# A change to a kernel

A Trainium2 kernel in raw Bass. Each change is traced through the code before it is run; then its result is given, and at the end why.

## The inputs

From the reference program:

~~~python
kernel_name = 'mk_seq_preln_d1_jaxref_r8_a8cc95'
~~~

The reference program's inputs, by name, type and shape:

~~~text
L0_attn_x: float32 [1, 2048, 256]
L0_attn_w_qkv: float32 [384, 256]
L0_attn_w_proj: float32 [256, 256]
L0_attn_q_gain: float32 [16]
L0_ffn_w_router: float32 [256, 8]
L0_ffn_w1: float32 [8, 256, 176]
L0_ffn_w2: float32 [8, 176, 256]
L0_ffn_w3: float32 [8, 256, 176]
L0_ffn_ws1: float32 [256, 352]
L0_ffn_ws2: float32 [352, 256]
L0_ffn_ws3: float32 [256, 352]
~~~

## The kernel

This version passes the check below. Parts that the changes do not touch are left out, as marked.

~~~python
from contextlib import ExitStack
import numpy as np
import concourse.bass as bass
from concourse import mybir
ALU = mybir.AluOpType
ACT = mybir.ActivationFunctionType
AX = mybir.AxisListType.X
F32 = mybir.dt.float32
F32R = mybir.dt.float32r
BF16 = mybir.dt.bfloat16
I32 = mybir.dt.int32
P = 128
T = 2048
D = 256
KD = D // P
NT = T // P
CH = 512
TPC = CH // P
NC = T // CH
NH, NKV, HD = 16, 4, 16
HPG = NH // NKV
QKV = (NH + 2 * NKV) * HD
HS = HPG + 1
SLOT = 64
KR = 3 * HD + 2
PAIRS = HPG // 2
VW = 32
GROUP = 128
E, F, FS = 8, 176, 352
FI = P // E
ME = F // FI
M_TILES = ME + -(-FS // P)
FALL = E * F + FS
RMS_EPS = 1.1920929e-07
LN_EPS = 1e-05
SCALE = HD ** -0.5
SMALL_STEPS = 11
EXP_LOW, EXP_HIGH = -80.0, 70.0
NPB = 4
NSB = 3
LAG = 2
UNITS = [(j, kt) for j in range(NC) for kt in range(TPC * (j + 1))]
NU = len(UNITS)
LAST_OF = [max(u for u, (c, _) in enumerate(UNITS) if c == j) for j in range(NC)]
RPC = 3
ROUNDS = RPC * NC
PIECES = [("up", w, k, part) for w in range(2) for k in range(KD) for part in range(3)]
UP_PIECES = len(PIECES)
PIECES += [("down", m0, m1) for m0, m1 in ((0, 3), (3, 6), (6, 9), (9, ME), (ME, M_TILES))]
PIECE_COLS = 3 * D
NST = 2
NEXT_ROUNDS = {26 + r: [("round", 1, r)] for r in range(ROUNDS - 2)}
NEXT_ROUNDS[NU - 1] = [("round", 1, r) for r in (ROUNDS - 2, ROUNDS - 1)]
FIRST_GROUP = {
    0: [("round", 0, 3)], 1: [("round", 0, 4), ("round", 0, 5)], 4: [("out", 0, 0)],
    8: [("round", 0, 6), ("round", 0, 7)], 9: [("round", 0, 8)], 12: [("out", 0, 1)],
    15: [("round", 0, 9)], 16: [("round", 0, 10)], 17: [("round", 0, 11)], 24: [("out", 0, 2)],
    **{31 + r: [("round", 1, r)] for r in range(ROUNDS - 4)},
    NU - 1: [("round", 1, r) for r in range(ROUNDS - 4, ROUNDS)],
}
MID_GROUP = {1: [("out", 1, 3)], 4: [("out", 0, 0)], 12: [("out", 0, 1)], 24: [("out", 0, 2)], **NEXT_ROUNDS}
LAST_GROUP = {
    1: [("out", 1, 3)], 4: [("out", 0, 0)], 9: [("weights",)], 12: [("out", 0, 1)],
    16: [("step", 0)], 18: [("step", 1)], 20: [("step", 2)], 21: [("step", 3)], 24: [("out", 0, 2)],
    28: [("step", 4)], 30: [("step", 5)], 32: [("step", 6)], 34: [("step", 7)], 36: [("step", 8)],
    NU - 1: [("out", 0, 3)],
}
STEPS = 9
STEP_AT = {2: 0, 4: 1, 5: 2, 6: 3, 9: 4, 10: 5, 11: 6, 13: 7, 14: 8}
def uses(schedule):
    return sum(len(v) for v in schedule.values())
X_FIRST = RPC
X_MID = X_FIRST + uses(FIRST_GROUP)
X_LAST = X_MID + (NKV - 2) * uses(MID_GROUP)
X_FFN = X_LAST + uses(LAST_GROUP)
LOW_PIECES = {3: range(0, 2), 11: range(2, 8), 23: range(8, 15), NU - 1: range(15, len(PIECES))}
def tile_rows(m):
    return P if m < M_TILES - 1 else FALL - (M_TILES - 1) * P
def first_col(u):
    j, kt = UNITS[u]
    return max(0, kt - TPC * j) * P
def on_diagonal(u):
    j, kt = UNITS[u]
    return kt >= TPC * j
def build(nc, x, w_qkv, w_proj, q_gain, w_router, w1, w2, w3, ws1, ws2, ws3, rope_cos, rope_sin, out):
    x_t = x.rearrange("a (t p) d -> (a p) t d", p=P)
    out_t = out.rearrange("a (t p) d -> (a p) t d", p=P)
    with ExitStack() as ctx:
        def sb(name, shape, dt, where=ctx):
            return where.enter_context(nc.sbuf_tensor(name, shape, dt))
        def sem(name):
            return ctx.enter_context(nc.semaphore(name))
        ident = sb("ident", [P, P], F32)
        ident_b = sb("ident_b", [P, P], BF16)
        below = sb("below", [P, E, E], F32)
        spread = sb("spread", [E, P], F32)
        cos_sb = sb("cos_sb", [P, NT, HD], F32)
        sin_sb = sb("sin_sb", [P, NT, HD], F32)
        gain = sb("gain", [P, NH], F32)
        shift = sb("shift", [P, NH], F32)
        small_w = sb("small_w", [P, 3, NH], F32)
        shift_parts = sb("shift_parts", [P, NH, 2], F32)
        wqT = sb("wqT", [P, KD, QKV], F32R)
        wpT = sb("wpT", [P, KD, D], F32R)
        wr_f = sb("wr_f", [P, KD, E], F32)
        wr = sb("wr", [P, KD, 2, E], F32R)
        stats = sb("stats", [P, NT, 6], F32)
        y_scale = sb("y_scale", [P, NT], F32)
        mv = sb("mv", [P, NT, 2], F32)
        sm = sb("sm", [P, 5, NT * HS], F32)
        x_aff = sb("x_aff", [P, 2, NT], F32)
        y_sb = sb("y_sb", [P, NT, D], F32)
        v_sb = sb("v_sb", [P, NT, VW], F32)
        o_sb = sb("o_sb", [P, CH], F32)
        rec = sb("rec", [P, TPC, HPG], F32)
        attn = ExitStack()
        qT = sb("qT", [P, 2, PAIRS, T], F32R, attn)
        kT = sb("kT", [P, 2, T], F32R, attn)
        prob = sb("prob", [P, NPB, HPG, CH], F32, attn)
        attn.close()
        ffn = ExitStack()
        ys = sb("ys", [P, TPC, D], F32, ffn)
        yT_hi = sb("yT_hi", [P, KD, CH], F32R, ffn)
        yT_lo = sb("yT_lo", [P, KD, CH], F32R, ffn)
        res = sb("res", [P, TPC, D], F32, ffn)
        xT2_hi = sb("xT2_hi", [P, KD, CH], F32R, ffn)
        xT2_lo = sb("xT2_lo", [P, KD, CH], F32R, ffn)
        sil = sb("sil", [P, 2, CH], F32, ffn)
        silc = sb("silc", [P, 2, CH], F32, ffn)
        cmp_ = sb("cmp_", [P, 2, TPC, E, E], F32, ffn)
        combT = sb("combT", [E, CH], F32, ffn)
        xc_hi = sb("xc_hi", [P, KD, CH], F32R, ffn)
        hid = sb("hid", [P, 2, CH], F32, ffn)
        hid_hi = sb("hid_hi", [P, 2, CH], F32R, ffn)
        hid_lo = sb("hid_lo", [P, 2, CH], F32R, ffn)
        o_f = sb("o_f", [P, TPC, D], F32, ffn)
        ffn.close()
        sb("hold_attention", [P, 2 * PAIRS * T + 2 * T + NPB * HPG * CH], F32)
        prep = ExitStack()
        qkv = sb("qkv", [P, NT, QKV], F32, prep)
        over = ExitStack()
        x_sb = sb("x_sb", [P, NT, D], F32, over)
        over.close()
        stack = sb("stack", [P, NT, 2 * (PAIRS + 1), SLOT], F32, prep)
        wk_a = sb("wk_a", [P, NT, HS, HD], F32, prep)
        wk_b = sb("wk_b", [P, NT, HS, HD], F32, prep)
        wk_c = sb("wk_c", [P, NT, HS, HD], F32, prep)
        part1 = sb("part1", [P, QKV * D // P], BF16, prep)
        part2 = sb("part2", [P, QKV * D // P + QKV * D // P // GROUP], BF16, prep)
        xT_hi = sb("xT_hi", [P, 2, KD, CH], F32R, prep)
        xT_lo = sb("xT_lo", [P, 2, KD, CH], F32R, prep)
        tern = sb("tern", [P, 2, 3, D], BF16, prep)
        wload = sb("wload", [P, 2, 3, D], F32, prep)
        wb_proj = sb("wb_proj", [P, 2 * D], BF16, prep)
        prep.close()
        w1_hi = sb("w1_hi", [P, KD, FALL], F32R)
        w1_lo = sb("w1_lo", [P, KD, FALL], F32R)
        w3_hi = sb("w3_hi", [P, KD, FALL], F32R)
        w3_lo = sb("w3_lo", [P, KD, FALL], F32R)
        stage = sb("stage", [P, NST, PIECE_COLS], F32)
        w2_hi = sb("w2_hi", [P, M_TILES, D], F32R)
        w2_lo = sb("w2_lo", [P, M_TILES, D], F32R)
        xc_lo = sb("xc_lo", [P, KD, CH], F32R)
        sc = sb("sc", [P, 6, TPC, E], F32)
        comb_b = sb("comb_b", [P, CH], F32)
        ps = ctx.enter_context(nc.psum_tensor("ps", [P, 8, CH], F32))
        O_BANK, X_BANK = 6, 7
        xb = ps[:, X_BANK, :].bitcast(BF16)
        ld_w = [sem("ld_w_qkv"), sem("ld_w_proj")]
        ld_x = [sem(f"ld_x{c}") for c in range(NC)]
        ld_small = sem("ld_small")
        ld_stage = [sem(f"ld_stage{i}") for i in range(NST)]
        ld_res = sem("ld_res")
        st_out = sem("st_out")
        consts = sem("consts")
        small_done = sem("small_done")
        pool_passed = sem("pool_passed")
        dve_passed = sem("dve_passed")
        vseq = sem("vseq")
        wb_ready = sem("wb_ready")
        sign_ready = sem("sign_ready")
        tern_ready = sem("tern_ready")
        ternT = sem("ternT")
        wT_ready = sem("wT_ready")
        aff_ready = sem("aff_ready")
        xn_ready = sem("xn_ready")
        xT_psum = sem("xT_psum")
        xT_hi_ready = sem("xT_hi_ready")
        xT_lo_ready = sem("xT_lo_ready")
        qkv_psum = sem("qkv_psum")
        qkv_ready = sem("qkv_ready")
        stack_ready = sem("stack_ready")
        x_full = sem("x_full")
        x_free = sem("x_free")
        v_ready = sem("v_ready")
        s_ready = sem("s_ready")
        exp_done = sem("exp_done")
        mask_done = sem("mask_done")
        pv_done = sem("pv_done")
        o_copied = sem("o_copied")
        piece_hi = sem("piece_hi")
        piece_done = sem("piece_done")
        ys_ready = sem("ys_ready")
        yT_hi_ready = sem("yT_hi_ready")
        x2_ready = sem("x2_ready")
        xc_hi_ready = sem("xc_hi_ready")
        logit_ready = sem("logit_ready")
        score_ready = sem("score_ready")
        comb_ready = sem("comb_ready")
        in_hi_ready = sem("in_hi_ready")
        in_lo_ready = sem("in_lo_ready")
        h1_ready = sem("h1_ready")
        h3_ready = sem("h3_ready")
        silc_ready = sem("silc_ready")
        sil_ready = sem("sil_ready")
        hid_ready = sem("hid_ready")
        hid_hi_ready = sem("hid_hi_ready")
        hid_lo_ready = sem("hid_lo_ready")
        down_done = sem("down_done")
        of_ready = sem("of_ready")
        def filled(j, m):
            return M_TILES * j + m + 3
        def reusable(j, m):
            return M_TILES * j + m + 1
        def step_use(j, n):
            if isinstance(j, int) and j == 0:
                return X_LAST + [v for u in sorted(LAST_GROUP) for v in LAST_GROUP[u]].index(("step", n)) + 1
            return X_FFN + STEPS * (j - 1) + n + 1
        def line(ap):
            return ap.rearrange("p t h d -> p (t h d)")
        def weight_parts(n, size):
            wb = (part1[:], wb_proj[:])[n]
            mag = (line(wk_a[:]), wload[:, 0, :, :].rearrange("p r d -> p (r d)"))[n]
            sign = wload[:, n, :, :].rearrange("p r d -> p (r d)")
            return wb[:, 0:size], mag[:, 0:size], sign[:, 0:size]
        def piece_parts(n):
            buf = stage[:, n % NST, :]
            if PIECES[n][0] == "up":
                _, w, k, part = PIECES[n]
                hi, lo = ((w1_hi, w1_lo), (w3_hi, w3_lo))[w]
                if part == 2:
                    return [(buf[:, 0:FS], hi[:, k, E * F:FALL], lo[:, k, E * F:FALL])]
                he = E // 2
                at = lambda z: z[:, k, 0:E * F].rearrange("p (m e i) -> p m e i", e=E, i=FI)[
                    :, :, part * he:(part + 1) * he]
                return [(buf[:, 0:he * F].rearrange("p (e m i) -> p m e i", e=he, i=FI), at(hi), at(lo))]
            _, m0, m1 = PIECES[n]
            spans = [(P, m0, m1)] if m1 <= ME else [(P, m0, m1 - 1), (tile_rows(m1 - 1), m1 - 1, m1)]
            return [(buf[0:rows, (a - m0) * D:(b - m0) * D].rearrange("p (m d) -> p m d", d=D),
                     w2_hi[0:rows, a:b, :], w2_lo[0:rows, a:b, :]) for rows, a, b in spans]
        block = ctx.enter_context(nc.Block())
        @block.sync
        def _(sp):
            sp.sem_inc(st_out, 16)
            sp.dma_start(x_sb[:, 0:TPC, :], x_t[:, 0:TPC, :]).then_inc(ld_x[0], 16)
            sp.dma_start(wload[:, 0, :, :], w_qkv.rearrange("(r p) d -> p r d", p=P)).then_inc(ld_w[0], 16)
            for c in range(1, NC):
                sp.dma_start(x_sb[:, TPC * c:TPC * (c + 1), :], x_t[:, TPC * c:TPC * (c + 1), :]).then_inc(ld_x[c], 16)
            sp.dma_start(gain[:], q_gain.partition_broadcast(P)).then_inc(ld_small, 16)
            sp.dma_start(wr_f[:], w_router.rearrange("(k p) e -> p k e", p=P)).then_inc(ld_small, 16)
            sp.dma_start(cos_sb[:], rope_cos.rearrange("(t p) d -> p t d", p=P)).then_inc(ld_small, 16)
            sp.dma_start(sin_sb[:], rope_sin.rearrange("(t p) d -> p t d", p=P)).then_inc(ld_small, 16)
            sp.dma_start(wload[:, 1, 0:2, :], w_proj.rearrange("(r p) d -> p r d", p=P)).then_inc(ld_w[1], 16)
            sp.wait_ge(s_ready, 2 * NU * (NKV - 1))
            sp.dma_start(res[:], x_t[:, 0:TPC, :]).then_inc(ld_res, 16)
            sp.wait_ge(x_free, X_LAST)
            for n, piece in enumerate(PIECES):
                if n >= NST:
                    sp.wait_ge(piece_done, n - NST + 1)
                buf, done = stage[:, n % NST, :], ld_stage[n % NST]
                if piece[0] == "up":
                    _, w, k, part = piece
                    rows = slice(k * P, (k + 1) * P)
                    if part < 2:
                        e0, e1 = part * E // 2, (part + 1) * E // 2
                        sp.dma_start(buf[:, 0:(e1 - e0) * F].rearrange("p (e f) -> p e f", f=F),
# ... lines 277 to 289 left out
            def store(j):
                sp.wait_ge(of_ready, j + 2)
                sp.dma_start(out_t[:, bass.ds(j * TPC, TPC), :], o_f[:]).then_inc(st_out, 16)
# ... lines 293 to 299 left out
        def _(pool):
# ... lines 301 to 322 left out
            def small(ins):
                steps["n"] += 1
                ins.then_inc(small_done, 1)
                pool.wait_ge(small_done, steps["n"])
            G = nc.gpsimd
# ... lines 328 to 346 left out
            def mask(g, u):
                pool.wait_ge(exp_done, NSB + 2 * NU * g + 2 * (u + 1))
                pool.sem_inc(pool_passed, 1)
                c0 = first_col(u)
                t = prob[:, u % NPB, :, c0:c0 + P]
                nc.gpsimd.affine_select(out=t, in_=t, compare_op=ALU.is_ge, fill=0.0, base=0,
                                        pattern=[[0, HPG], [1, P]], channel_multiplier=-1).then_inc(mask_done, 1)
            def low_piece(n):
                pool.wait_ge(piece_hi, n + 1)
                for src, hi, lo in piece_parts(n):
                    ins = nc.gpsimd.tensor_tensor(lo, src, hi.bitcast(F32), ALU.subtract)
                ins.then_inc(piece_done, 1)
            with pool.Fori(0, NKV - 1) as g:
                for u in range(NU):
                    if on_diagonal(u):
                        mask(g, u)
            for u in range(NU):
                if on_diagonal(u):
                    mask(NKV - 1, u)
                for n in LOW_PIECES.get(u, ()):
                    low_piece(n)
            with pool.Fori(0, NC) as j:
# ... lines 369 to 376 left out
        def _(act):
            def normalise():
                act.wait_ge(aff_ready, 1)
                for t in range(TPC):
                    ins = nc.scalar.activation(x_sb[:, t, :], x_sb[:, t, :], ACT.Identity, bias=x_aff[:, 1, t:t + 1],
                                               scale=x_aff[:, 0, t:t + 1])
                ins.then_inc(xn_ready, 1)
            def high_part_x(c):
                act.wait_ge(xT_psum, c + 1)
                if c >= 2:
                    act.wait_ge(qkv_psum, TPC * (c - 1))
                nc.scalar.copy(xT_hi[:, c % 2], ps[:, 2 * (c % 2):2 * (c % 2) + 2, :]).then_inc(xT_hi_ready, 1)
            def take_qkv(c):
                for t in range(TPC * c, TPC * (c + 1)):
                    act.wait_ge(qkv_psum, t + 1)
                    nc.scalar.copy(qkv[:, t, :], ps[:, 4 + t % 3, 0:QKV]).then_inc(qkv_ready, 1)
            def magnitude_and_sign(n, size):
                wb, mag, sign = weight_parts(n, size)
                act.wait_ge(wb_ready, n + 1)
                nc.scalar.activation(mag, wb, ACT.Abs).then_inc(sign_ready, 1)
                nc.scalar.activation(sign, wb, ACT.Sign).then_inc(sign_ready, 1)
# ... lines 398 to 409 left out
            def exps(g, u):
                c0 = first_col(u)
                for hf in range(2):
                    n = 2 * u + hf
                    act.wait_ge(s_ready, 2 * NU * g + n + 1)
                    if hf == 0:
                        act.wait_ge(pv_done, NU * g + u + 1)
                    b = 2 * (n % NSB)
                    nc.scalar.activation(prob[:, u % NPB, 2 * hf:2 * hf + 2, c0:CH], ps[:, b:b + 2, c0:CH],
                                         ACT.Exp, scale=SCALE).then_inc(exp_done, 1)
            def high_part(n, j):
                act.wait_ge(x_full, step_use(j, n))
                if n < 2:
                    nc.scalar.copy(yT_hi[:, n % 2, :], ps[:, X_BANK, :]).then_inc(yT_hi_ready, 1)
                else:
                    if n == 4 and not (isinstance(j, int) and j == 0):
                        act.wait_ge(in_hi_ready, j)
                        act.wait_ge(in_lo_ready, j)
                    nc.scalar.copy(xc_hi[:, n % 2, :], ps[:, X_BANK, :]).then_inc(xc_hi_ready, 1)
            def step(n, j):
                if n in (0, 1, 4, 5):
                    high_part(n, j)
                if n == 6:
                    act.wait_ge(logit_ready, j + 1)
                    nc.scalar.activation(sc[:, 1], sc[:, 0], ACT.Exp, scale=-1.0).then_inc(score_ready, 1)
            with act.Fori(0, NKV - 1) as g:
                for u in range(NU):
                    exps(g, u)
            for u in range(NU):
                exps(NKV - 1, u)
                for kind, *args in LAST_GROUP.get(u - 2, ()):
                    if kind == "step":
                        step(args[0], 0)
            def hand_over(j):
                act.wait_ge(h3_ready, M_TILES * j + 1)
                act.wait_ge(xc_hi_ready, 2 * j + 2)
                nc.scalar.copy(xT2_hi[:], xc_hi[:].bitcast(F32)).then_inc(in_hi_ready, 1)
            def feed_forward(j, following):
                for m in range(M_TILES + 1):
# ... lines 449 to 453 left out
                    if m >= 1:
# ... lines 455 to 458 left out
                        nc.scalar.copy(hid_hi[0:r, q % 2, :], hid[0:r, q % 2, :]).then_inc(hid_hi_ready, 1)
                    if following and m in STEP_AT:
                        step(STEP_AT[m], j + 1)
                if following:
                    hand_over(j + 1)
            act.wait_ge(s_ready, 2 * NU * NKV)
            hand_over(0)
            act.wait_ge(pv_done, NPB + NU * NKV)
            with act.Fori(0, NC - 1) as j:
                feed_forward(j, True)
            feed_forward(NC - 1, False)
        @block.vector
        def _(dve):
            chain = {"n": 0, "base": 0}
            def link(ins):
                chain["n"] += 1
                ins.then_inc(vseq, 1)
                dve.wait_ge(vseq, chain["base"] + chain["n"])
            def looped(turn, per_turn):
                chain["before"] = chain["base"] + chain["n"]
                chain["base"], chain["n"] = chain["before"] + turn * per_turn, 0
            def loop_ends(turns, per_turn):
                assert chain["n"] == per_turn, (chain["n"], per_turn)
                chain["base"], chain["n"] = chain["before"] + turns * per_turn, 0
            V = nc.vector
            def rsqrt(n, src, mult, eps):
                a, i, y, t = (sm[:, q, 0:n] for q in (0, 1, 3, 2))
                link(V.tensor_scalar(a, src, mult, eps, ALU.mult, ALU.add))
                link(V.tensor_single_scalar(i.bitcast(I32), a.bitcast(I32), 1, ALU.logical_shift_right))
                link(V.tensor_scalar(y.bitcast(I32), i.bitcast(I32), -1.0, float(0x5f3759df), ALU.mult, ALU.add))
                for _ in range(3):
                    link(V.tensor_tensor(t, y, y, ALU.mult))
                    link(V.scalar_tensor_tensor(t, t, -0.5, a, ALU.mult, ALU.mult))
                    link(V.scalar_tensor_tensor(y, t, 1.5, y, ALU.add, ALU.mult))
                return y
            def round_weights(n, rows):
                dve.wait_ge(ld_w[n], 16)
                wb, _, _ = weight_parts(n, rows * D)
                V.tensor_copy(wb, wload[:, n, 0:rows, :].rearrange("p r d -> p (r d)")).then_inc(wb_ready, 1)
            def group_scales(n, rows):
                gr, size = rows * D // GROUP, rows * D
                _, mag, _ = weight_parts(n, size)
                scale_b = part2[:, size:size + gr]
                total, low, scale_f = sm[:, 0, 0:gr], sm[:, 2, 0:gr], sm[:, 1, 0:gr]
                dve.wait_ge(sign_ready, 2 * n + 1)
                link(V.tensor_reduce(total, mag.rearrange("p (g c) -> p g c", g=gr), AX, ALU.add))
                link(V.tensor_single_scalar(scale_b, total, 1.0 / GROUP, ALU.mult))
                link(V.tensor_single_scalar(scale_b, scale_b, FLOOR, ALU.max))
                V.tensor_copy(scale_f, scale_b)
                link(V.tensor_single_scalar(low, scale_b, 257.0 / 512.0, ALU.mult))
# ... lines 509 to 525 left out
            def statistics_x(c0, c1):
                for c in range(c0, c1):
                    dve.wait_ge(ld_x[c], 16)
                    for t in range(TPC * c, TPC * (c + 1)):
                        ins = V.bn_stats(stats[:, t, :], x_sb[:, t, :])
                link(ins)
            def affine_x(c0, c1):
                t0, t1 = TPC * c0, TPC * c1
                for t in range(t0, t1):
                    ins = V.bn_aggr(mv[:, t, :], stats[:, t, :])
                link(ins)
                rs = rsqrt(t1 - t0, mv[:, t0:t1, 1], 1.0, LN_EPS)
                V.tensor_copy(x_aff[:, 0, t0:t1], rs)
                ins = V.scalar_tensor_tensor(x_aff[:, 1, t0:t1], mv[:, t0:t1, 0], -1.0, rs, ALU.mult, ALU.mult)
                ins.then_inc(aff_ready, c1 - c0)
            def low_part_x(c):
                dve.wait_ge(xT_hi_ready, c + 1)
                b = 2 * (c % 2)
                V.tensor_tensor(xT_lo[:, c % 2], ps[:, b:b + 2, :], xT_hi[:, c % 2].bitcast(F32), ALU.subtract
                                ).then_inc(xT_lo_ready, 1)
# ... lines 546 to 569 left out
            def rotate(t0, t1):
                nt = t1 - t0
                a, b, c = wk_a[:, t0:t1], wk_b[:, t0:t1], wk_c[:, t0:t1]
                flat = lambda ap: ap.rearrange("p t h d -> p (t h d)")
                cos = cos_sb[:, t0:t1].unsqueeze(2).broadcast_to([P, nt, HS, HD])
                V.tensor_tensor(a, b, cos, ALU.mult)
                for to, frm in ((0, half), (half, 0)):
                    sin = sin_sb[:, t0:t1, to:to + half].unsqueeze(2).broadcast_to([P, nt, HS, half])
                    ins = V.tensor_tensor(c[:, :, :, to:to + half], b[:, :, :, frm:frm + half], sin, ALU.mult)
                link(ins)
                link(V.tensor_tensor(flat(b), flat(a), flat(c), ALU.add))
            def split(g, t0, t1):
                nt = t1 - t0
                q, k = wk_b[:, t0:t1, 0:HPG, :], wk_b[:, t0:t1, HPG, :]
                to = stack[:, t0:t1]
                if isinstance(g, int) and g == 0:
                    dve.wait_ge(xT_psum, 2 if t0 == 0 else NC)
                    V.memset(to[:, :, HPG:, KR - 2:KR], 1.0)
# ... lines 588 to 600 left out
            def next_use():
                xuse["n"] += 1
                dve.wait_ge(x_full, xuse["base"] + xuse["n"])
            def take_rounds(par, r0, r1):
                for r in range(r0, r1):
                    next_use()
                    c, i = r // RPC, r % RPC
                    to = slice(c * CH, (c + 1) * CH)
                    if i < PAIRS:
                        V.tensor_copy(qT[:, bass.ds(par, 1), i, to].rearrange("p a c -> p (a c)"),
                                      ps[:, X_BANK, :]).then_inc(x_free, 1)
                    else:
                        V.tensor_copy(kT[:, bass.ds(par, 1), to].rearrange("p a c -> p (a c)"),
                                      ps[:, X_BANK, :]).then_inc(x_free, 1)
            def values(g):
                dve.wait_ge(pv_done, NPB + NU * g)
                V.tensor_copy(v_sb[:, :, 0:HD], qkv[:, :, bass.ds(g * HD + (NH + NKV) * HD, HD)]
                              ).then_inc(v_ready, 1)
            def copy_output(g, j):
                dve.wait_ge(pv_done, NPB + NU * g + LAST_OF[j] + 1)
                V.tensor_copy(o_sb[:], ps[:, O_BANK, :]).then_inc(o_copied, 1)
            def take_output(g, j):
                next_use()
                o = ps[:, X_BANK, :].rearrange("p (t h d) -> p t h d", t=TPC, h=HPG)
                link(V.reciprocal(rec[:], o[:, :, :, HD]))
                for t in range(TPC):
                    ins = V.tensor_tensor(
                        y_sb[:, TPC * j + t, bass.ds(g * HPG * HD, HPG * HD)].rearrange("p (h d) -> p h d", d=HD),
                        o[:, t, :, 0:HD], rec[:, t, :].unsqueeze(2).broadcast_to([P, HPG, HD]), ALU.mult)
                ins.then_inc(x_free, 1)
            def output(g, j):
                copy_output(g, j)
                take_output(g, j)
# ... lines 634 to 671 left out
            PER_GROUP = 23
# ... lines 673 to 689 left out
            def high_piece(n):
                loads = [1 if p[0] == "up" else E if p[2] <= ME else M_TILES - ME for p in PIECES]
                dve.wait_ge(ld_stage[n % NST], 16 * sum(loads[n % NST:n + 1:NST]))
                for src, hi, _ in piece_parts(n):
                    ins = V.tensor_copy(hi, src)
                ins.then_inc(piece_hi, 1)
            def rows_of(j):
                return y_sb[:, bass.ds(j * TPC, TPC), :]
            def statistics(rows):
                dve.sem_inc(dve_passed, 1)
                for t in range(TPC):
                    ins = V.bn_stats(stats[:, t, :], rows[:, t, :])
                link(ins)
                dve.sem_inc(dve_passed, 1)
                for t in range(TPC):
                    ins = V.bn_aggr(mv[:, t, :], stats[:, t, :])
                link(ins)
            def rms_y(j):
                for t in range(TPC):
                    ins = V.bn_stats(stats[:, t, :], rows_of(j)[:, t, :])
                link(ins)
                for t in range(TPC):
                    ins = V.bn_aggr(mv[:, t, :], stats[:, t, :])
                link(ins)
                ms = sm[:, 4, 0:TPC]
                link(V.tensor_tensor(ms, mv[:, 0:TPC, 0], mv[:, 0:TPC, 0], ALU.mult))
                link(V.tensor_tensor(ms, ms, mv[:, 0:TPC, 1], ALU.add))
                link(V.tensor_copy(y_scale[:, TPC * j:TPC * (j + 1)], rsqrt(TPC, ms, 1.0, RMS_EPS)))
            def scale_y(j):
                for t in range(TPC):
                    ins = V.tensor_tensor(ys[:, t, :], rows_of(j)[:, t, :],
                                          y_scale[:, bass.ds(j * TPC + t, 1)].broadcast_to([P, D]), ALU.mult)
                ins.then_inc(ys_ready, 1)
            def low_part(n, j):
                next_use()
                hi, lo, ready = (yT_hi, yT_lo, yT_hi_ready) if n < 2 else (xc_hi, xc_lo, xc_hi_ready)
                dve.wait_ge(ready, 2 * j + n % 2 + 1)
                V.tensor_tensor(lo[:, n % 2, :], ps[:, X_BANK, :], hi[:, n % 2, :].bitcast(F32), ALU.subtract
                                ).then_inc(x_free, 1)
            def add_residual(n, j):
                next_use()
                if n == 2:
                    dve.wait_ge(ld_res, 16 * j + 16)
                t0 = 2 * (n - 2)
                flat = lambda ap: ap.rearrange("p t d -> p (t d)")
                V.tensor_tensor(flat(rows_of(j)[:, t0:t0 + 2, :]), ps[:, X_BANK, :], flat(res[:, t0:t0 + 2, :]), ALU.add
                                ).then_inc(x_free, 1)
            def scale_x2(j):
                for t in range(TPC):
                    ins = V.tensor_scalar(ys[:, t, :], rows_of(j)[:, t, :], mv[:, t, 0:1], sm[:, 3, t:t + 1],
                                          ALU.subtract, ALU.mult)
                ins.then_inc(x2_ready, 1)
            def logits(j):
                next_use()
                lg = ps[:, X_BANK, 0:TPC * 2 * E].rearrange("p (t c e) -> p t e c", t=TPC, c=2)
                link(V.tensor_reduce(sc[:, 0], lg, AX, ALU.add))
                dve.sem_inc(x_free, 1)
                dve.sem_inc(logit_ready, 1)
# ... lines 748 to 766 left out
            def take_combine(n, j):
                next_use()
                if n == 7:
                    V.tensor_copy(combT[:], ps[0:E, X_BANK, :]).then_inc(x_free, 1)
                else:
                    if not isinstance(j, int):
                        dve.wait_ge(silc_ready, ME * j)
                    V.tensor_copy(comb_b[:], ps[:, X_BANK, :]).then_inc(x_free, 1)
            def hand_over(j):
                dve.wait_ge(h3_ready, M_TILES * j + 1)
                V.tensor_copy(xT2_lo[:], xc_lo[:].bitcast(F32)).then_inc(in_lo_ready, 1)
            g = NKV - 1
            take_output(g - 1, NC - 1)
            output(g, 0)
            for n in range(3):
                high_piece(n)
            group_scales(1, D // P)
            ternary(1, D // P)
            high_piece(3)
            next_use()
            V.tensor_copy(wpT[:].rearrange("p k c -> p (k c)"), xb[:, 0:KD * D]).then_inc(x_free, 1)
            output(g, 1)
            high_piece(4)
            high_piece(5)
            rms_y(0)
            scale_y(0)
            high_piece(6)
            low_part(0, 0)
            high_piece(7)
            low_part(1, 0)
            high_piece(8)
            add_residual(2, 0)
            add_residual(3, 0)
            high_piece(9)
            output(g, 2)
            high_piece(10)
            dve.wait_ge(x_free, step_use(0, 3))
            statistics(rows_of(0))
            rsqrt(TPC, mv[:, 0:TPC, 1], 1.0, LN_EPS)
            scale_x2(0)
            high_piece(11)
            low_part(4, 0)
            rms_y(1)
            high_piece(12)
            low_part(5, 0)
            high_piece(13)
            logits(0)
            combine(0)
            high_piece(14)
            take_combine(7, 0)
            high_piece(15)
            rms_y(2)
            take_combine(8, 0)
            high_piece(16)
            copy_output(g, 3)
            hand_over(0)
            take_output(g, 3)
            assert xuse["n"] == uses(LAST_GROUP)
            dve.wait_ge(x_free, X_FFN)
            rms_y(3)
            def feed_forward(j, following):
                for m in range(M_TILES + 1):
                    if m < M_TILES:
                        r = tile_rows(m)
                        if m < ME:
                            dve.wait_ge(silc_ready, ME * j + m + 1)
                            a = silc[:, m % 2, :]
                        else:
                            dve.wait_ge(sil_ready, filled(j, m))
                            a = sil[0:r, m % 2, :]
                        dve.wait_ge(h3_ready, M_TILES * j + m + 2)
                        dve.wait_ge(hid_hi_ready, reusable(j, m))
                        dve.wait_ge(hid_lo_ready, reusable(j, m))
                        V.tensor_tensor(hid[0:r, m % 2, :], a, ps[0:r, 2 + m % 2, :], ALU.mult).then_inc(hid_ready, 1)
                    if m >= 1:
                        q = m - 1
                        r = tile_rows(q)
                        dve.wait_ge(hid_hi_ready, filled(j, q))
                        dve.wait_ge(down_done, reusable(j, q))
                        V.tensor_tensor(hid_lo[0:r, q % 2, :], hid[0:r, q % 2, :], hid_hi[0:r, q % 2, :].bitcast(F32),
                                        ALU.subtract).then_inc(hid_lo_ready, 1)
                    if not following:
                        continue
                    i = j + 1
                    if m == 0:
                        scale_y(i)
                    elif m == 7:
                        dve.wait_ge(x_free, step_use(i, 3))
                        statistics(rows_of(i))
                    elif m == 8:
                        rsqrt(TPC, mv[:, 0:TPC, 1], 1.0, LN_EPS)
                        scale_x2(i)
                    n = STEP_AT.get(m)
                    if n in (0, 1, 4, 5):
                        low_part(n, i)
                    elif n in (2, 3):
                        add_residual(n, i)
                    elif n == 6:
                        logits(i)
                        combine(i)
                    elif n in (7, 8):
                        take_combine(n, i)
                if following:
                    hand_over(j + 1)
                dve.wait_ge(down_done, filled(j, M_TILES - 1))
                dve.wait_ge(st_out, 16 * j + 16)
                V.tensor_tensor(o_f[:].rearrange("p t d -> p (t d)"), ps[:, 4:6, :].rearrange("p b c -> p (b c)"),
                                rows_of(j).rearrange("p t d -> p (t d)"), ALU.add).then_inc(of_ready, 1)
            PER_CHUNK = 25
            with dve.Fori(0, NC - 1) as j:
                looped(j, PER_CHUNK)
                xuse["base"], xuse["n"] = X_FFN + STEPS * j, 0
                feed_forward(j, True)
                loop_ends(NC - 1, PER_CHUNK)
            feed_forward(NC - 1, False)
        @block.tensor
        def _(pe):
            M = nc.tensor.matmul
            pe.sem_inc(exp_done, NSB)
            pe.sem_inc(pv_done, NPB)
            pe.sem_inc(o_copied, 1)
            pe.sem_inc(h3_ready, 1)
            pe.sem_inc(of_ready, 1)
            for counter in (sil_ready, hid_ready, hid_hi_ready, hid_lo_ready, down_done):
                pe.sem_inc(counter, 2)
            pe.wait_ge(consts, 13)
            def turn_ternary(n, rows):
                pe.wait_ge(tern_ready, n + 1)
                for k in range(KD):
                    for r in range(rows):
                        o = (k * rows + r) * P
                        ins = nc.tensor.transpose(xb[:, o:o + P], tern[:, n, r, k * P:(k + 1) * P], ident_b[:])
                return ins
            def turn_x(c):
                pe.wait_ge(xn_ready, c + 1)
                if c >= 2:
                    pe.wait_ge(xT_lo_ready, c - 1)
                for k in range(KD):
                    for t in range(TPC):
                        ins = nc.tensor.transpose(ps[:, 2 * (c % 2) + k, t * P:(t + 1) * P],
                                                  x_sb[:, TPC * c + t, k * P:(k + 1) * P], ident[:])
                ins.then_inc(xT_psum, 1)
            def project(c):
                pe.wait_ge(xT_hi_ready, c + 1)
                pe.wait_ge(xT_lo_ready, c + 1)
                if c == 0:
                    pe.wait_ge(wT_ready, 1)
                for t in range(TPC * c, TPC * (c + 1)):
                    if t >= 3:
                        pe.wait_ge(qkv_ready, t - 2)
                    n = 0
                    for part in (xT_hi, xT_lo):
                        for k in range(KD):
                            o = (t % TPC) * P
                            ins = M(ps[:, 4 + t % 3, 0:QKV], part[:, c % 2, k, o:o + P], wqT[:, k, :],
                                    start=(n == 0), stop=(n == 2 * KD - 1))
                            n += 1
                    ins.then_inc(qkv_psum, 1)
            turn_x(0)
            turn_ternary(0, QKV // P).then_inc(ternT, 1)
            project(0)
            turn_x(1)
            for c in range(1, NC):
                if c + 1 < NC:
                    turn_x(c + 1)
                project(c)
            pe.wait_ge(qkv_ready, NT)
            xuse = {"base": 0, "n": 0}
            def next_use():
                pe.wait_ge(x_free, xuse["base"] + xuse["n"])
                xuse["n"] += 1
            def turn_round(r, parts):
                pe.wait_ge(stack_ready, parts)
                if not (isinstance(xuse["base"], int) and xuse["base"] + xuse["n"] == 0):
                    next_use()
                else:
                    xuse["n"] += 1
                    pe.wait_ge(wT_ready, 1)
                c, i = r // RPC, r % RPC
                for t in range(TPC):
                    ins = nc.tensor.transpose(ps[:, X_BANK, t * P:(t + 1) * P],
                                              stack[:, TPC * c + t, 2 * i:2 * i + 2, :].rearrange("p s c -> p (s c)"),
                                              ident[:])
                ins.then_inc(x_full, 1)
            def scores(g, u, par):
                j, kt = UNITS[u]
                c0 = first_col(u)
                for hf in range(2):
                    n = 2 * u + hf
                    prev = n - NSB if n >= NSB else [q - 2 * NU for q in range(2 * NU) if q % NSB == n][-1]
                    pe.wait_ge(exp_done, NSB + 2 * NU * g + prev + 1)
                    for h in range(2):
                        rows = slice(SLOT * h, SLOT * h + KR)
                        ins = M(ps[:, 2 * (n % NSB) + h, c0:CH], kT[rows, par, kt * P:(kt + 1) * P],
                                qT[rows, par, hf, j * CH + c0:(j + 1) * CH], start=True, stop=True,
                                tile_position=(SLOT * h, 0))
                    ins.then_inc(s_ready, 1)
            diagonal = [u for u in range(NU) if on_diagonal(u)]
            def times_values(g, u):
                j, kt = UNITS[u]
                c0 = first_col(u)
                if u == 0:
                    pe.wait_ge(v_ready, g + 1)
                if kt == 0:
                    pe.wait_ge(o_copied, NC * g + j + 1)
                if on_diagonal(u):
                    pe.wait_ge(mask_done, len(diagonal) * g + diagonal.index(u) + 1)
                else:
                    pe.wait_ge(exp_done, NSB + 2 * NU * g + 2 * (u + 1))
                for h in range(HPG):
                    ins = M(ps[VW * h:VW * (h + 1), O_BANK, c0:CH], v_sb[:, kt, :], prob[:, u % NPB, h, c0:CH],
                            start=(kt == 0), stop=(u == LAST_OF[j]), skip_group_check=True,
                            tile_position=(0, VW * h))
                ins.then_inc(pv_done, 1)
            def turn_output(g, j):
                pe.wait_ge(o_copied, NC * g + j + 2)
                next_use()
                for t in range(TPC):
                    ins = nc.tensor.transpose(ps[:, X_BANK, t * P:(t + 1) * P], o_sb[:, t * P:(t + 1) * P], ident[:])
                ins.then_inc(x_full, 1)
            def turn_half(src, k):
                for t in range(TPC):
                    ins = nc.tensor.transpose(ps[:, X_BANK, t * P:(t + 1) * P], src[:, t, k * P:(k + 1) * P], ident[:])
                ins.then_inc(x_full, 1)
            def step(n, j):
                if n in (0, 1):
                    pe.wait_ge(ys_ready, j + 1)
                    next_use()
                    turn_half(ys, n)
                elif n in (2, 3):
                    next_use()
                    for t in range(2 * (n - 2), 2 * (n - 2) + 2):
                        i = 0
                        for part in (yT_hi, yT_lo):
                            for k in range(KD):
                                o = (t % 2) * D
                                ins = M(ps[:, X_BANK, o:o + D], part[:, k, t * P:(t + 1) * P], wpT[:, k, :],
                                        start=(i == 0), stop=(i == 2 * KD - 1))
                                i += 1
                    ins.then_inc(x_full, 1)
                elif n in (4, 5):
                    pe.wait_ge(x2_ready, j + 1)
                    next_use()
                    turn_half(ys, n - 4)
                elif n == 6:
                    next_use()
                    for t in range(TPC):
                        i = 0
                        for part in (xc_hi, xc_lo):
                            for k in range(KD):
                                o = t * 2 * E
                                ins = M(ps[:, X_BANK, o:o + 2 * E], part[:, k, t * P:(t + 1) * P],
                                        wr[:, k].rearrange("p c e -> p (c e)"), start=(i == 0), stop=(i == 2 * KD - 1))
                                i += 1
                    ins.then_inc(x_full, 1)
                elif n == 7:
                    pe.wait_ge(comb_ready, j + 1)
                    next_use()
                    for t in range(TPC):
                        ins = nc.tensor.transpose(ps[0:E, X_BANK, t * P:(t + 1) * P], sc[:, 5, t, :], ident[:])
                    ins.then_inc(x_full, 1)
                else:
                    next_use()
                    M(ps[:, X_BANK, :], spread[:], combT[:], start=True, stop=True).then_inc(x_full, 1)
            def exchange(g, schedule, q, parts_next):
                for kind, *args in schedule.get(q, ()):
                    if kind == "out":
                        turn_output(g - args[0], args[1])
                    elif kind == "round" and args[0] == 1:
                        turn_round(args[1], parts_next)
                        if args[1] == RPC - 1:
                            xuse["first chunk"] = xuse["n"]
                    elif kind == "round":
                        turn_round(args[1], 1 + args[1] // RPC)
                    elif kind == "weights":
                        pe.wait_ge(tern_ready, 2)
                        next_use()
                        turn_ternary(1, D // P).then_inc(x_full, 1)
                    else:
                        step(args[0], 0)
            def attend(g, schedule, following, parts_next=None):
                for q in range(NU):
                    u = q + LAG
                    if u < NU:
                        if isinstance(g, int) and g == 0 and UNITS[u][1] == 0 and UNITS[u][0] > 0:
                            pe.wait_ge(x_free, xuse["base"] + xuse["n"])
                        scores(g, u, g % 2)
                    elif following:
                        if u == NU:
                            pe.wait_ge(x_free, xuse["base"] + xuse["first chunk"])
                        scores(g + 1, u - NU, (g + 1) % 2)
                    times_values(g, q)
                    exchange(g, schedule, q, parts_next)
            for r in range(RPC):
                turn_round(r, 1)
            pe.wait_ge(x_free, RPC)
            for u in range(LAG):
                scores(0, u, 0)
            attend(0, FIRST_GROUP, True, NC + 1)
            assert xuse["n"] == X_MID
            for g in range(1, NKV - 1):
                xuse["base"], xuse["n"] = X_MID + (g - 1) * uses(MID_GROUP), 0
                attend(g, MID_GROUP, True, NC + 1 + g)
                assert xuse["n"] == uses(MID_GROUP)
            xuse["base"], xuse["n"] = X_LAST, 0
            attend(NKV - 1, LAST_GROUP, False)
            assert xuse["n"] == uses(LAST_GROUP)
            pe.wait_ge(piece_done, UP_PIECES)
            def up(j, m):
                r = tile_rows(m)
                if m == 0:
                    pe.wait_ge(in_hi_ready, j + 1)
                    pe.wait_ge(in_lo_ready, j + 1)
                for hi, lo, bank, done in ((w1_hi, w1_lo, 0, h1_ready), (w3_hi, w3_lo, 2, h3_ready)):
                    pe.wait_ge(sil_ready if bank == 0 else hid_ready, reusable(j, m))
                    n = 0
                    for k in range(KD):
                        for w, a in ((hi, xT2_hi), (hi, xT2_lo), (lo, xT2_hi)):
                            ins = M(ps[0:r, bank + m % 2, :], w[:, k, m * P:m * P + r], a[:, k, :],
                                    start=(n == 0), stop=(n == 3 * KD - 1))
                            n += 1
                    ins.then_inc(done, 1)
            def down(j, m):
                r = tile_rows(m)
                if m == 0:
                    pe.wait_ge(piece_done, len(PIECES))
                    pe.wait_ge(of_ready, j + 1)
                pe.wait_ge(hid_hi_ready, filled(j, m))
                for t in range(TPC):
                    for w in (w2_hi, w2_lo):
                        o = (t % 2) * D
                        M(ps[:, 4 + t // 2, o:o + D], hid_hi[0:r, m % 2, t * P:(t + 1) * P], w[0:r, m, :],
                          start=(m == 0 and w is w2_hi and t % 2 == 0), stop=False, skip_group_check=True)
                pe.wait_ge(hid_lo_ready, filled(j, m))
                for t in range(TPC):
                    o = (t % 2) * D
                    ins = M(ps[:, 4 + t // 2, o:o + D], hid_lo[0:r, m % 2, t * P:(t + 1) * P], w2_hi[0:r, m, :],
                            start=False, stop=(m == M_TILES - 1), skip_group_check=True)
                ins.then_inc(down_done, 1)
            def feed_forward(j, following):
                for m in range(M_TILES + 2):
                    if m < M_TILES:
                        up(j, m)
                    if m >= 2:
                        down(j, m - 2)
                    if following and m in STEP_AT:
                        step(STEP_AT[m], j + 1)
            with pe.Fori(0, NC - 1) as j:
                xuse["base"], xuse["n"] = X_FFN + STEPS * j, 0
                feed_forward(j, True)
            feed_forward(NC - 1, False)
_INS = {
    "x": "L0_attn_x", "w_qkv": "L0_attn_w_qkv", "w_proj": "L0_attn_w_proj", "q_gain": "L0_attn_q_gain",
    "w_router": "L0_ffn_w_router", "w1": "L0_ffn_w1", "w2": "L0_ffn_w2", "w3": "L0_ffn_w3",
    "ws1": "L0_ffn_ws1", "ws2": "L0_ffn_ws2", "ws3": "L0_ffn_ws3",
}
FLOOR = 2.0 ** -27 * 1.34375
def rope_tables():
    inv = (np.float32(1.0) / np.float32(10000.0) ** (np.arange(0, HD, 2, dtype=np.float32) / np.float32(HD)))
    angle = np.outer(np.arange(T, dtype=np.float32), inv.astype(np.float32)).astype(np.float32)
    c, s = np.cos(angle).astype(np.float32), np.sin(angle).astype(np.float32)
    return np.concatenate([c, c], 1), np.concatenate([s, -s], 1)
def kernel(**inputs):
    import concourse.bacc as _bacc
    from concourse.bass_utils import run_bass_kernel_spmd as _run
    nc = _bacc.Bacc("TRN2", target_bir_lowering=False, num_devices=1)
    arrays, args = {}, {}
    def give(name, a):
        a = np.ascontiguousarray(a)
        arrays[f"in_{name}"] = a
        args[name] = nc.dram_tensor(f"in_{name}", a.shape, mybir.dt.from_np(a.dtype), kind="ExternalInput").ap()
    for name, key in _INS.items():
        give(name, inputs[key])
    cos, sin = rope_tables()
    give("rope_cos", cos)
    give("rope_sin", sin)
    args["out"] = nc.dram_tensor("out", (1, T, D), F32, kind="ExternalOutput").ap()
    build(nc, **args)
    r = _run(nc, [arrays], core_ids=[0])
    return r.results[0]["out"]
~~~

## The check

Each version is built for the chip and then run in the instruction-level simulator with its race detector on. The run must end, and the outputs must be finite and agree with the reference within bounds. A version can fail by a data race, a semaphore race, a deadlock, NaN or inf, wrong values, a read of memory that it has not written, or a refusal by the build. The simulator fills memory that was never written with NaN and refuses most reads of bytes that still belong to an earlier tile. The race detector takes semaphore waits and drains, with what follows from them, as order. Queue order serves between TensorE's matmuls and transposes, except in the row-tile case below; on another engine it does not order a compute instruction's write after an earlier compute instruction's read, whatever the distance. It also counts as data races, when nothing orders them, two engines on one PSUM bank and 32-partition quadrant, reads included; two matmuls from different row tiles of one tiling mode into one bank and quadrant; and two Pool instructions in which different Q7 cores both read or both write the same 16 partitions, the cores being counted from each operand's start partition. A wait on an engine's compute instruction covers its earlier compute instructions. Most reads of SBUF or PSUM bytes last written under another tensor's name are refused, padding included.

## Change 1, to the kernel above

~~~diff
--- before.py
+++ after.py
@@ -39,7 +39,14 @@
 NPB = 4
 NSB = 3
 LAG = 2
-UNITS = [(j, kt) for j in range(NC) for kt in range(TPC * (j + 1))]
+def chunk_order(j):
+    full, diagonal = list(range(TPC * j)), list(range(TPC * j, TPC * (j + 1)))
+    if not full:
+        return diagonal
+    each = len(full) // TPC
+    return [kt for i, d in enumerate(diagonal) for kt in (d, *full[i * each:(i + 1) * each])]
+UNITS = [(j, kt) for j in range(NC) for kt in chunk_order(j)]
+FIRST_OF = [min(u for u, (c, _) in enumerate(UNITS) if c == j) for j in range(NC)]
 NU = len(UNITS)
 LAST_OF = [max(u for u, (c, _) in enumerate(UNITS) if c == j) for j in range(NC)]
 RPC = 3
@@ -967,7 +974,7 @@
                 c0 = first_col(u)
                 if u == 0:
                     pe.wait_ge(v_ready, g + 1)
-                if kt == 0:
+                if u == FIRST_OF[j]:
                     pe.wait_ge(o_copied, NC * g + j + 1)
                 if on_diagonal(u):
                     pe.wait_ge(mask_done, len(diagonal) * g + diagonal.index(u) + 1)
@@ -975,7 +982,7 @@
                     pe.wait_ge(exp_done, NSB + 2 * NU * g + 2 * (u + 1))
                 for h in range(HPG):
                     ins = M(ps[VW * h:VW * (h + 1), O_BANK, c0:CH], v_sb[:, kt, :], prob[:, u % NPB, h, c0:CH],
-                            start=(kt == 0), stop=(u == LAST_OF[j]), skip_group_check=True,
+                            start=(u == FIRST_OF[j]), stop=(u == LAST_OF[j]), skip_group_check=True,
                             tile_position=(0, VW * h))
                 ins.then_inc(pv_done, 1)
             def turn_output(g, j):
@@ -1048,7 +1055,7 @@
                 for q in range(NU):
                     u = q + LAG
                     if u < NU:
-                        if isinstance(g, int) and g == 0 and UNITS[u][1] == 0 and UNITS[u][0] > 0:
+                        if isinstance(g, int) and g == 0 and u in FIRST_OF[1:]:
                             pe.wait_ge(x_free, xuse["base"] + xuse["n"])
                         scores(g, u, g % 2)
                     elif following:
~~~

### Trace

1. Hunks in diff order.
 - Hunk 1 replaces kt order inside each chunk by `chunk_order(j)` and adds `FIRST_OF`. It touches `UNITS`, hence `first_col`, `on_diagonal`, the kT/qT slices, prob slots `u % NPB` and every unit-indexed schedule.
 - Hunk 2: the `o_copied` wait in `times_values` keys on `u == FIRST_OF[j]`.
 - Hunk 3: `start` of the O_BANK (bank 6) matmuls keys on the same test.
 - Hunk 4: the group-0 `x_free` wait in `attend` keys on `u in FIRST_OF[1:]`.

2. The order by hand.
 - j=0 gives 0,1,2,3 (units 0..3).
 - j=1 has each=1 and gives 4,0,5,1,6,2,7,3 (units 4..11).
 - j=2 has each=2 and gives 8,0,1,9,2,3,10,4,5,11,6,7 (units 12..23).
 - j=3 has each=3 and gives 12,0,1,2,13,3,4,5,14,6,7,8,15,9,10,11 (units 24..39).
 - NU stays 40, LAST_OF stays [3,11,23,39], and FIRST_OF is [0,4,12,24].
 - Diagonal units were 0..3, 8..11, 20..23, 36..39. They are now 0..3, 4,6,8,10, 12,15,18,21, 24,28,32,36. There are still 16 per group, so mask_done totals are unchanged.

3. Does the accumulation in bank 6 start over all columns? The first unit of each chunk has kt = 4j, so `first_col` = 0 and its `start=True` matmuls write columns 0..511 of every quadrant. Later diagonals with c0 = 128, 256, 384 add to columns whose bits are already set. The Trainium skill's PSUM page says `first_mm` clears bank × quadrants, and each head h uses its own quadrant 32h, so the heads stay apart. The last unit of chunk 1 (kt=3) has c0=0. The sum is the same set of terms. The `o_copied` wait NC*g+j+1 still precedes the first write of the chunk.

4. Are kT and qT of chunk j present for its diagonal tile, now read first?
 - Group 0: unit 4 is scored at q=2. Rounds 3,4,5 were issued at q=0 and q=1, so n=6 and `x_free >= 6` covers kT chunk 1 (round 5).
 - Unit 12 at q=10 follows rounds 6,7 (q=8) and 8 (q=9).
 - Unit 24 at q=22 follows rounds 9,10,11 (q=15..17).
 - Groups 1 to 3: `turn_output` at q=1 does `next_use`, waiting on all uses of the previous group, its rounds up to 11 included. Unit 4 is scored at q=2, after that. Availability is covered.

5. Prob slots. ACT waits `pv_done >= NU*g+u+1`. With the initial 4, that means unit u-4 is consumed, and that unit's PE matmul itself waited for its mask or exponentials. Exps, mask and matmul use the same c0. No unordered access appears.

6. Pool order, groups 0 to 2. `mask(g, u)` runs in ascending u and PE waits for `diagonal.index(u) + 1`, also ascending. In the printed loop body nothing stands between masks, so each mask needs only exp_done of its unit. These groups progress, as far as the printed Pool lines show.

7. Pool order, group 3. The unrolled loop does `mask` and then `for n in LOW_PIECES.get(u, ())`. `LOW_PIECES[3] = range(0, 2)`, so after mask 3 the queue holds low_piece(0), low_piece(1) and only then mask 4. Before the change the next mask was for unit 8. Question: can low_piece(0) finish without mask 4?
 - low_piece(0) begins with `pool.wait_ge(piece_hi, n + 1)`, that is piece_hi >= 1. `piece_hi` is raised by `high_piece` on Vector.
 - Vector's group-3 order is `take_output(g - 1, NC - 1)`, `output(g, 0)`, then `for n in range(3): high_piece(n)`. high_piece(0) therefore stands behind `output(3, 0)`.
 - `output(3, 0)` first waits pv_done >= 4+120+3+1 = 128. Units 0..3 of group 3 give 4+120+4 = 128, so it passes and copies o_sb.
 - `take_output(3, 0)` then calls `next_use()`, waiting x_full for the second use of LAST_GROUP, value X_LAST+2.
 - That use is `4: [("out", 0, 0)]`. PE issues it in `exchange` at q=4, after `times_values(3, 4)`.
 - Unit 4 is now kt=4 of chunk 1, on the diagonal, so `times_values` waits mask_done >= 16*3+4+1 = 53. Masks through unit 3 give 52.
 - The 53rd increment is mask 4 on Pool, behind low_piece(0).

8. Can another increment break the circle? x_full is raised on PE only by transposes and matmuls standing in its program order. At q=4 the earlier use, out(1,3) at q=1, has already been taken by `take_output(2, 3)`. PE waits on its own sequencer, so it cannot reach out(0,0) past the mask_done wait. The only printed `piece_hi` increment is `high_piece`, in Vector order behind the blocked `next_use`. Vector waits for PE, PE waits for Pool, and Pool waits for Vector. No timing alters this.

9. The old order as a comparison: unit 4 was kt=0 of chunk 1, off the diagonal, and waited for exp_done, not for mask_done. PE reached exchange 4, Vector went on to high_piece(0), and Pool finished before mask 8 was needed. The coupling between `LOW_PIECES` and the positions of diagonals is what broke.

10. Remaining places. The same pattern recurs at u=11: `range(2, 8)` includes piece 4, whose high part stands behind `output(g, 1)` and its use at q=12, while unit 12 is now diagonal with its mask behind that piece. After `LOW_PIECES[23] = range(8, 15)` comes mask 24, while low_piece(10) needs high_piece(10), behind `output(g, 2)` whose use is at q=24. Both would also close a circle. ACT's LAST_GROUP steps shift with no unit and add nothing. No SBUF size changes.

11. Weighing. PSUM start, kT/qT availability and slot reuse hold. The three-engine wait at group 3, unit 4 follows from printed lines on every schedule, and the left-out lines sit outside the loops concerned. The forecast is a deadlock there, with mask_done standing at 52 where PE wants 53, before any output is stored.

Verdict before the run: it deadlocks (chance of passing: 2 in 100).

### Result

The version deadlocked.

~~~text
DeadlockException: Deadlock detected!
simulate(): machine quiescent with 35 timeline(s) still parked — deadlock:
  core 0 I-1012: parked on SemWait { wait: SyncWait { sync_type: semaphore, id: 132, ant_name: Some("s_ready"), wait_mode: sem_ge_imm, wait_value: Some(255), wait_reg: None }, receive_overhead_ns: 4 }
  core 0 I-2345: parked on SemWait { wait: SyncWait { sync_type: semaphore, id: 129, ant_name: Some("x_full"), wait_mode: sem_ge_imm, wait_value: Some(61), wait_reg: None }, receive_overhead_ns: 7 }
  core 0 I-323: parked on SemWait { wait: SyncWait { sync_type: semaphore, id: 137, ant_name: Some("piece_hi"), wait_mode: sem_ge_imm, wait_value: Some(1), wait_reg: None }, receive_overhead_ns: 35 }
[cut]
~~~

## Trying a fix

Step 7's circle: Pool I-323 wants `piece_hi` 1, Vector I-2345 `x_full` 61 = X_LAST + 2, ACT I-1012 `s_ready` 255 (unit 7). The cut hides PE's line. `LOW_PIECES` must follow the moved diagonals, including step 10's two places.

~~~diff
--- before.py
+++ after.py
@@ -81,5 +81,5 @@
 X_LAST = X_MID + (NKV - 2) * uses(MID_GROUP)
 X_FFN = X_LAST + uses(LAST_GROUP)
-LOW_PIECES = {3: range(0, 2), 11: range(2, 8), 23: range(8, 15), NU - 1: range(15, len(PIECES))}
+LOW_PIECES = {4: range(0, 2), 12: range(2, 7), 21: range(7, 10), 32: range(10, 15), NU - 1: range(15, len(PIECES))}
 def tile_rows(m):
     return P if m < M_TILES - 1 else FALL - (M_TILES - 1) * P
~~~

Before masks 6, 15, 24 and 36, PE can finish exchanges 5, 14, 23 and 35; the pieces placed there need only exchanges 4, 12, 21 and 32. Staging adds that piece n loads after low piece n-2: pieces 0, 2, 7 and 10 still run before Vector's stall blocks their masks. Piece order and space are unchanged. The remaining risk is a wait in a left-out line, or a fault hidden behind the deadlock. Chance of passing: 91 in 100.

The patched version passed the check.

The run confirms that the circle is gone and that none shows later in the group; it was not run on a chip, and the keys 12, 21 and 32 were not tested one by one. The patch cures the fault without a new wait. It keeps the new unit order, and moves pieces 0 to 7 and 10 to 14 to later units and pieces 8 and 9 to an earlier one. No other printed place needs mending.

## Why change 1 failed

The rule is that each engine's stream runs in program order and a semaphore wait holds back what follows it. It comes from the code's in-order waits; the Trainium skill's hang page names unsatisfiable semaphore waits as a cause of hangs. Before the change, the first low pieces stood ahead of unit 8's mask, which PE did not need to reach exchange 4. A chip would hang too, as the circle lies in the program's own waits; not run.

The trace in hindsight. The forecast was right. Step 7 decided it, and step 8 closed the circle by finding no other source for the increments. The ACT wait fits PE stopped at q=4, since scores through unit 6 give 240 + 14 = 254.

Step 10's further circles recount correctly: `low_piece(4)` before mask 12 and `low_piece(10)` before mask 24. The failing run stopped before reaching either. The patched version has neither, as piece 4 now follows mask 12 and piece 10 follows mask 32. Step 6 rested on the printed Pool lines only. The patched version's pass supports steps 3 to 5 on start flags, kT/qT availability and prob slots.

To carry over. When a reordering of work units moves which units need a signal from another engine, such as a mask, recheck every schedule keyed by unit number on that engine. For each wait placed ahead of such a signal, confirm that its producer does not depend on that signal, directly or through other engines.
